# A change to a kernel

A Trainium2 kernel in Tile. Each change is traced through the code before it is run; then its result is given, and at the end why.

## The inputs

From the reference program:

~~~python
kernel_name = 'mk_hybrid_d1_jaxref_r4_de6e15'
~~~

The reference program's inputs, by name, type and shape:

~~~text
L0_attn_a_x: float32 [8, 512, 256]
L0_attn_a_ln1_g: float32 [256]
L0_attn_a_ln1_b: float32 [256]
L0_attn_a_ln2_g: float32 [256]
L0_attn_a_ln2_b: float32 [256]
L0_attn_a_rms_w: float32 [256]
L0_attn_a_in_proj_w: float32 [256, 512]
L0_attn_a_conv_w: float32 [256, 4]
L0_attn_a_conv_b: float32 [256]
L0_attn_a_x_proj_w: float32 [256, 96]
L0_attn_a_dt_proj_w: float32 [64, 256]
L0_attn_a_dt_proj_b: float32 [256]
L0_attn_a_A_log: float32 [256, 16]
L0_attn_a_D_param: float32 [256]
L0_attn_a_out_proj_w: float32 [256, 256]
L0_attn_a_ffn_w1: float32 [256, 1024]
L0_attn_a_ffn_b1: float32 [1024]
L0_attn_a_ffn_w2: float32 [1024, 256]
L0_attn_a_ffn_b2: float32 [256]
L0_attn_b_w_att_val: float32 [16, 16, 16]
L0_attn_b_wv_w: float32 [256, 256]
L0_attn_b_wv_b: float32 [256]
L0_attn_b_out_w: float32 [256, 256]
L0_attn_b_out_b: float32 [256]
L0_ffn_wf: float32 [256, 256]
L0_ffn_uf: float32 [256, 256]
L0_ffn_bf: float32 [256]
L0_ffn_wi: float32 [256, 256]
L0_ffn_ui: float32 [256, 256]
L0_ffn_bi: float32 [256]
L0_ffn_wc: float32 [256, 256]
L0_ffn_uc: float32 [256, 256]
L0_ffn_bc: float32 [256]
L0_ffn_wo: float32 [256, 256]
L0_ffn_uo: float32 [256, 256]
L0_ffn_bo: float32 [256]
L0_ffn_in_c: float32 [256]
~~~

## The kernel

This version passes the check below.

~~~python
from contextlib import ExitStack
import concourse.bass as bass
import concourse.tile as tile
from concourse import mybir
from concourse._compat import with_exitstack
from concourse.bass import ts
from concourse.masks import make_identity
F32 = mybir.dt.float32
AF = mybir.ActivationFunctionType
ALU = mybir.AluOpType
AX = mybir.AxisListType
PSUM = bass.MemoryType.PSUM
P = 128
B = 8
L = 512
E = 256
KC = E // P
TC = L // P
NS = 16
CG = P // NS
UNITS = E // CG
QR = 4
KCONV = 4
R = 64
FF = 4 * E
FC = FF // P
H = 16
DH = E // H
HP = 32
HG = P // HP
G = H // HG
EPS = 1e-5
_VECS = [
    ("rms_w", KC),
    ("conv_b", KC),
    ("dt_b", KC),
    ("D", KC),
    ("g2", KC),
    ("b2", KC),
    ("ffn_b1", FC),
    ("bf", KC),
    ("bi", KC),
    ("bc", KC),
    ("in_c", KC),
    ("conv_w", KC * KCONV),
    ("wv_b", KC),
    ("A_log", UNITS),
]
_ROWS = ["ln1_g", "ln1_b", "ffn_b2"]
_ROWS2 = ["bo", "out_b"]
class Ctx:
    pass
def token_stats(cx, x, name):
    nc = cx.nc
    st = cx.small.tile([P, TC, 6], F32, tag="st", name=f"st_{name}")
    mv = cx.small.tile([P, TC, 2], F32, tag="mv", name=f"mv_{name}")
    for c in range(TC):
        nc.vector.bn_stats(st[:, c, :], x[:, c, :])
    for c in range(TC):
        nc.vector.bn_aggr(mv[:, c, :], st[:, c, :])
    return mv
def inv_sqrt(cx, v, scales, name):
    nc = cx.nc
    n = len(scales)
    ve = cx.small.tile([P, n, TC], F32, tag=f"ve{n}", name=f"ve_{name}")
    r = cx.small.tile([P, n, TC], F32, tag=f"rs{n}", name=f"rs_{name}")
    for i, (scale, eps) in enumerate(scales):
        nc.vector.tensor_scalar(ve[:, i, :], v, scale, eps, ALU.mult, ALU.add)
    nc.gpsimd.tensor_tensor(
        r.rearrange("p n c -> p (n c)"),
        ve.rearrange("p n c -> p (n c)"),
        cx.neg_half[:, : n * TC],
        ALU.pow,
    )
    return r
def layernorm_scales(cx, x, name, scales=((1.0, EPS),)):
    nc = cx.nc
    mv = token_stats(cx, x, name)
    neg = cx.small.tile([P, TC], F32, tag="neg", name=f"neg_{name}")
    nc.vector.tensor_scalar_mul(neg, mv[:, :, 0], -1.0)
    r = inv_sqrt(cx, mv[:, :, 1], scales, name)
    nb = cx.small.tile([P, len(scales), TC], F32, tag=f"nb{len(scales)}", name=f"nb_{name}")
    for i in range(len(scales)):
        nc.gpsimd.tensor_mul(nb[:, i, :], neg, r[:, i, :])
    return [(r[:, i, :], nb[:, i, :]) for i in range(len(scales))]
def normalize(cx, out, x, scales):
    r, nb = scales
    for c in range(TC):
        cx.nc.scalar.activation(
            out[:, c, :], x[:, c, :], AF.Identity, bias=nb[:, c : c + 1], scale=r[:, c : c + 1]
        )
def to_channels(cx, src, k, tag, name, bufs=None):
    ps = cx.psum.tile([P, L], F32, tag=tag, name=name, bufs=bufs)
    for c in range(TC):
        cx.nc.tensor.transpose(ps[:, ts(c, P)], src[:, c, ts(k, P)], cx.ident)
    return ps
def load_a(cx, w):
    nc, pool = cx.nc, cx.wa
    a = Ctx()
    nc.sync.dma_start(cx.X[0], w["x"][0].rearrange("(c p) d -> p c d", p=P))
    a.in_proj = pool.tile([P, KC, 2 * E], F32, name="w_in")
    nc.sync.dma_start(a.in_proj, w["in_proj"].rearrange("(k p) m -> p k m", p=P))
    nc.sync.dma_start(cx.X[1], w["x"][1].rearrange("(c p) d -> p c d", p=P))
    a.x_proj = pool.tile([P, KC, R + 2 * NS], F32, name="w_x")
    nc.sync.dma_start(a.x_proj, w["x_proj"].rearrange("(k p) m -> p k m", p=P))
    a.dt_proj = pool.tile([R, E], F32, name="w_dt")
    nc.sync.dma_start(a.dt_proj, w["dt_proj"])
    a.out_proj = pool.tile([P, KC, E], F32, name="w_op")
    nc.sync.dma_start(a.out_proj, w["out_proj"].rearrange("(k p) m -> p k m", p=P))
    a.w1 = pool.tile([P, KC, FF], F32, name="w_1")
    nc.sync.dma_start(a.w1, w["w1"].rearrange("(k p) m -> p k m", p=P))
    a.w2 = pool.tile([P, FC, E], F32, name="w_2")
    nc.sync.dma_start(a.w2, w["w2"].rearrange("(k p) m -> p k m", p=P))
    for b in (2, 3, 4):
        nc.sync.dma_start(cx.X[b], w["x"][b].rearrange("(c p) d -> p c d", p=P))
    nc.gpsimd.dma_start(cx.gw, w["gates"].rearrange("g (k p) m -> p g k m", p=P))
    a.A = pool.tile([P, UNITS], F32, name="neg_a")
    nc.scalar.activation(a.A, cx.v["A_log"], AF.Exp)
    nc.vector.tensor_scalar_mul(a.A, a.A, -1.0)
    a.sum = pool.tile([P, QR, HP], F32, name="sum")
    nc.gpsimd.memset(a.sum, 0.0)
    for r in range(QR):
        nc.vector.tensor_reduce(
            a.sum[:, r, r * CG : (r + 1) * CG],
            cx.ident.rearrange("p (c s) -> p c s", s=NS),
            AX.X,
            ALU.add,
        )
    return a
def mamba_in(cx, a, t, b):
    nc, v = cx.nc, cx.v
    n = f"a{b}"
    def stats():
        t.x = cx.X[b]
        t.outer, t.inner = layernorm_scales(cx, t.x, n, ((1.0, EPS), (1.0 + EPS, EPS * EPS)))
    def center():
        t.h = cx.tok.tile([P, TC, E], F32, tag="hh", bufs=1, name=f"h_{n}")
        normalize(cx, t.h, t.x, t.inner)
    def affine():
        nc.vector.tensor_mul(t.h, t.h, cx.rows3["ln1_g"])
        nc.vector.tensor_add(t.h, t.h, cx.rows3["ln1_b"])
    def square():
        t.ms = cx.small.tile([P, TC], F32, tag="ms", name=f"ms_{n}")
        sq = cx.ch.tile([P, E], F32, tag="sq", bufs=1, name=f"sq_{n}")
        for c in range(TC):
            nc.scalar.activation(sq, t.h[:, c, :], AF.Square, accum_out=t.ms[:, c : c + 1])
    def rms():
        t.rms = inv_sqrt(cx, t.ms, ((1.0 / E, EPS),), f"{n}_r")
    def outer():
        t.u = cx.tok.tile([P, TC, E], F32, tag="u", bufs=3, name=f"u_{n}")
        normalize(cx, t.u, t.x, t.outer)
    def residual():
        nc.vector.tensor_add(t.u, t.u, t.h)
    def scale():
        for c in range(TC):
            nc.scalar.activation(
                t.h[:, c, :], t.h[:, c, :], AF.Copy, scale=t.rms[:, 0, c : c + 1]
            )
        t.hT = cx.ch.tile([P, KC, L], F32, tag="T", bufs=3, name=f"hT_{n}")
        t.xi = cx.ch.tile([P, KC, KCONV - 1 + L], F32, tag="xi", bufs=1, name=f"xi_{n}")
        t.xc = cx.ch.tile([P, KC, L], F32, tag="xc", name=f"xc_{n}")
        t.zs = cx.ch.tile([P, KC, L], F32, tag="zs", name=f"zs_{n}")
        nc.gpsimd.memset(t.xi[:, :, 0 : KCONV - 1], 0.0)
    def turn(k):
        ps = to_channels(cx, t.h, k, "mm", f"ps_hT_{n}_{k}")
        nc.scalar.activation(t.hT[:, k, :], ps, AF.Copy, scale=v["rms_w"][:, k : k + 1])
    def proj(m):
        ps = cx.psum.tile([P, L], F32, tag="mm", name=f"ps_in_{n}_{m}")
        for k in range(KC):
            nc.tensor.matmul(
                ps, a.in_proj[:, k, ts(m, P)], t.hT[:, k, :], start=(k == 0), stop=(k == KC - 1)
            )
        if m < KC:
            nc.scalar.copy(t.xi[:, m, KCONV - 1 :], ps)
            nc.scalar.activation(
                t.xc[:, m, :],
                ps,
                AF.Identity,
                bias=v["conv_b"][:, m : m + 1],
                scale=v["conv_w"][:, (m + 1) * KCONV - 1 : (m + 1) * KCONV],
            )
        else:
            t.z = getattr(t, "z", []) + [ps]
    def conv(k):
        for j in range(KCONV - 1):
            nc.vector.scalar_tensor_tensor(
                t.xc[:, k, :],
                t.xi[:, k, j : j + L],
                v["conv_w"][:, k * KCONV + j : k * KCONV + j + 1],
                t.xc[:, k, :],
                ALU.mult,
                ALU.add,
            )
    def silu_z():
        for k, ps in enumerate(t.z):
            nc.scalar.activation(t.zs[:, k, :], ps, AF.Silu)
    def silu_x():
        nc.scalar.activation(t.xc, t.xc, AF.Silu)
    def xproj():
        ps = cx.psum.tile([P, L], F32, tag="mm", name=f"ps_x_{n}")
        for k in range(KC):
            nc.tensor.matmul(
                ps[: R + 2 * NS, :],
                a.x_proj[:, k, :],
                t.xc[:, k, :],
                start=(k == 0),
                stop=(k == KC - 1),
            )
        t.dbc = cx.ch.tile([R + 2 * NS, L], F32, tag="dbc", bufs=1, name=f"dbc_{n}")
        nc.scalar.copy(t.dbc, ps[: R + 2 * NS, :])
        t.bc_d = cx.dram.tile([2 * NS, L], F32, tag="bc", name=f"bc_{n}")
        nc.scalar.dma_start(t.bc_d, t.dbc[R : R + 2 * NS, :])
        t.dl = cx.ch.tile([P, KC, L], F32, tag="dl", bufs=1, name=f"dl_{n}")
        t.e = cx.tok.tile([P, KC, L], F32, tag="h", name=f"e_{n}")
    def dt(m):
        ps = cx.psum.tile([P, L], F32, tag="mm", name=f"ps_dt_{n}_{m}")
        nc.tensor.matmul(ps, a.dt_proj[:, ts(m, P)], t.dbc[:R, :], start=True, stop=True)
        bias = v["dt_b"][:, m : m + 1]
        nc.scalar.activation(t.dl[:, m, :], ps, AF.Relu, bias=bias)
        nc.scalar.activation(t.e[:, m, :], ps, AF.Abs, bias=bias)
    def rows():
        t.B = cx.bcast.tile([P, L], F32, tag="B", name=f"B_{n}")
        t.C = cx.bcast.tile([P, L], F32, tag="C", name=f"C_{n}")
        for i, to in enumerate((t.B, t.C)):
            nc.sync.dma_start(
                to, t.bc_d[i * NS : (i + 1) * NS, :].unsqueeze(0).to_broadcast([CG, NS, L])
            )
    def soft_exp():
        t.w = cx.tok.tile([P, KC, L], F32, tag="h", name=f"w_{n}")
        nc.scalar.activation(t.e, t.e, AF.Exp, scale=-1.0)
        nc.scalar.activation(t.w, t.e, AF.Identity, bias=cx.one)
    def soft_rest():
        nc.vector.scalar_tensor_tensor(t.e, t.w, -1.0, t.e, ALU.add, ALU.subtract)
        nc.vector.tensor_sub(t.dl, t.dl, t.e)
    def soft_ln():
        nc.scalar.activation(t.w, t.w, AF.Ln)
    def soft():
        nc.vector.tensor_add(t.dl, t.dl, t.w)
        t.dx = cx.ch.tile([P, KC, L], F32, tag="dx", bufs=1, name=f"dx_{n}")
        nc.vector.tensor_mul(t.dx, t.dl, t.xc)
    def store(what):
        d = cx.dram.tile([KC, P, L], F32, tag=what, name=f"{what}_dram_{n}")
        nc.sync.dma_start(d.rearrange("k p l -> p k l"), getattr(t, what))
        setattr(t, what + "_d", d)
    pieces = {
        f.__name__: f
        for f in (
            stats, center, affine, square, rms, outer, residual, scale, silu_z, silu_x, xproj,
            rows, soft_exp, soft_rest, soft_ln, soft,
        )
    }
    for what in ("dl", "dx"):
        pieces[f"store_{what}"] = lambda what=what: store(what)
    for name, f, count in (("turn", turn, KC), ("proj", proj, 2 * KC), ("conv", conv, KC), ("dt", dt, KC)):
        for i in range(count):
            pieces[f"{name}{i}"] = lambda f=f, i=i: f(i)
    return pieces
def unit_channels(u):
    return u // 16, u % 4, u // 4 % 4
def load_unit(cx, t, b, u, what):
    k, j, r = unit_channels(u)
    pair = getattr(t, what + "_rep")
    if u % 2 == 0:
        pair[u // 2] = cx.rep.tile(
            [P, 2, L], F32, tag=what, bufs=3, name=f"{what}_rep_a{b}_{u}"
        )
    c0 = j * HP + r * CG
    src = getattr(t, what + "_d")[k, c0 : c0 + CG, :]
    cx.nc.sync.dma_start(
        pair[u // 2][:, u % 2, :], src.unsqueeze(1).to_broadcast([CG, NS, L])
    )
def decay(cx, a, t, b, u):
    t.da[u] = cx.psum.tile([P, L], F32, tag="da", bufs=3, name=f"da_a{b}_{u}")
    cx.nc.scalar.activation(
        t.da[u], t.dl_rep[u // 2][:, u % 2, :], AF.Exp, scale=a.A[:, u : u + 1]
    )
def increments(cx, t, b, pair):
    t.bx[pair] = cx.scan.tile([P, 2, L], F32, tag="bx", bufs=2, name=f"bx_a{b}_{pair}")
    cx.nc.gpsimd.tensor_mul(
        t.bx[pair], t.dx_rep[pair], t.B.unsqueeze(1).to_broadcast([P, 2, L])
    )
def scan_pair(cx, t, b, pair):
    units = (2 * pair, 2 * pair + 1)
    hs = {}
    for u in units:
        hs[u] = cx.psum.tile([P, L], F32, tag="hs", name=f"hs_a{b}_{u}")
        cx.nc.vector.tensor_tensor_scan(
            hs[u], t.da[u], t.bx[pair][:, u % 2, :], 0.0, ALU.mult, ALU.add
        )
    for u in units:
        t.hc[u] = cx.scan.tile([P, L], F32, tag="hc", bufs=6, name=f"hc_a{b}_{u}")
        cx.nc.vector.tensor_mul(t.hc[u], hs[u], t.C)
def sum_states(cx, a, t, b, quad):
    k, r = quad // QR, quad % QR
    if r == 0:
        t.y[k] = cx.psum.tile([P, L], F32, tag="y", bufs=1, name=f"y_a{b}_{k}")
    for j in range(4):
        cx.nc.tensor.matmul(
            t.y[k][head(j), :],
            a.sum[:, r, :],
            t.hc[4 * quad + j],
            start=(r == 0),
            stop=(r == QR - 1),
        )
def mamba_out(cx, a, t, b):
    nc, v = cx.nc, cx.v
    n = f"o{b}"
    def gate_out(k):
        nc.vector.scalar_tensor_tensor(
            t.xc[:, k, :], t.xc[:, k, :], v["D"][:, k : k + 1], t.y[k], ALU.mult, ALU.add
        )
        nc.vector.tensor_mul(t.zs[:, k, :], t.zs[:, k, :], t.xc[:, k, :])
    def proj(i):
        c0 = 2 * i
        ps = cx.psum.tile([P, 2, E], F32, tag="mm", name=f"ps_op_{n}_{c0}")
        for i in range(2):
            for k in range(KC):
                nc.tensor.matmul(
                    ps[:, i, :],
                    t.zs[:, k, ts(c0 + i, P)],
                    a.out_proj[:, k, :],
                    start=(k == 0),
                    stop=(k == KC - 1),
                )
        t.proj[c0] = ps
    def add_proj():
        for c0, ps in t.proj.items():
            nc.vector.tensor_add(t.u[:, c0 : c0 + 2, :], t.u[:, c0 : c0 + 2, :], ps)
    def bias():
        nc.gpsimd.tensor_add(t.x, t.x, cx.rows3["ffn_b2"])
    def residual():
        nc.gpsimd.tensor_add(t.x, t.x, t.u)
    def stats():
        t.scales = layernorm_scales(cx, t.u, n)
    def norm():
        t.un = cx.tok.tile([P, TC, E], F32, tag="h", name=f"un_{n}")
        normalize(cx, t.un, t.u, t.scales[0])
        t.h2 = cx.ch.tile([P, KC, L], F32, tag="T", bufs=3, name=f"h2_{n}")
    def turn(k):
        ps = to_channels(cx, t.un, k, "mm", f"ps_h2_{n}_{k}")
        nc.scalar.activation(
            t.h2[:, k, :],
            ps,
            AF.Identity,
            bias=v["b2"][:, k : k + 1],
            scale=v["g2"][:, k : k + 1],
        )
    def up(i):
        half, m0 = i // 4, i % 4 * 2
        if m0 == 0:
            t.f = cx.ch.tile([P, FC, L // 2], F32, tag="f", bufs=1, name=f"f_{n}_{half}")
        ps = cx.psum.tile([P, 2, L // 2], F32, tag="mm", name=f"ps_f_{n}_{i}")
        for m in range(2):
            for k in range(KC):
                nc.tensor.matmul(
                    ps[:, m, :],
                    a.w1[:, k, ts(m0 + m, P)],
                    t.h2[:, k, ts(half, L // 2)],
                    start=(k == 0),
                    stop=(k == KC - 1),
                )
        for m in range(2):
            nc.scalar.activation(
                t.f[:, m0 + m, :],
                ps[:, m, :],
                AF.Relu,
                bias=v["ffn_b1"][:, m0 + m : m0 + m + 1],
            )
    def down(c):
        ps = cx.psum.tile([P, E], F32, tag="mm", name=f"ps_f2_{n}_{c}")
        for m in range(FC):
            nc.tensor.matmul(
                ps,
                t.f[:, m, ts(c % 2, P)],
                a.w2[:, m, :],
                start=(m == 0),
                stop=(m == FC - 1),
            )
        t.down[c] = ps
    def add(c):
        nc.vector.tensor_add(t.x[:, c, :], t.x[:, c, :], t.down[c])
    t.proj, t.down = {}, {}
    pieces = {f.__name__: f for f in (add_proj, bias, residual, stats, norm)}
    for name, f, count in (
        ("gate", gate_out, KC), ("proj", proj, 2), ("turn", turn, KC), ("up", up, 8),
        ("down", down, TC), ("add", add, TC),
    ):
        for i in range(count):
            pieces[f"{name}{i}"] = lambda f=f, i=i: f(i)
    return pieces
GATES = (("f", 0.5), ("i", 0.5), ("g", 1.0))
WO = 3
def first_state(cx, name):
    s = cx.state.tile([P, KC, L], F32, tag="c", name=f"c_{name}_in")
    for k in range(KC):
        cx.nc.vector.tensor_copy(
            s[:, k, :], cx.twice_c[:, k : k + 1].to_broadcast([P, L])
        )
    return s
def gate(cx, n, g, m, xT, s, act, tag):
    nc = cx.nc
    ps = cx.psum.tile([P, L], F32, tag=tag, name=f"ps_{GATES[g][0]}{m}_{n}")
    for at, rhs in ((g, xT), (4 + g, s)):
        for k in range(KC):
            nc.tensor.matmul(
                ps,
                cx.gw[:, at, k, ts(m, P)],
                rhs[:, k, :],
                start=(at == g and k == 0),
                stop=(at != g and k == KC - 1),
            )
    nc.scalar.activation(
        act, ps, AF.Tanh, bias=cx.gate_b[:, g * KC + m : g * KC + m + 1], scale=GATES[g][1]
    )
def recurrent_step(cx, d, b, tok, tok_tag, ch, ch_tag):
    nc = cx.nc
    n = f"{d.name}{b}"
    t = Ctx()
    def stats():
        t.x = cx.X[b]
        t.scales = layernorm_scales(cx, t.x, n)
    def norm():
        t.xn = tok.tile([P, TC, E], F32, tag=tok_tag, name=f"xn_{n}")
        normalize(cx, t.xn, t.x, t.scales[0])
    def turn(k):
        if k == 0:
            t.xT = ch.tile([P, KC, L], F32, tag=ch_tag[0], bufs=ch_tag[1], name=f"xT_{n}")
        ps = to_channels(cx, t.xn, k, cx.fill, f"ps_xT_{n}_{k}")
        nc.scalar.copy(t.xT[:, k, :], ps)
        if k == KC - 1 and d.keep:
            d.xT[b] = cx.xdram.tile([P, KC, L], F32, tag=f"xT{b}", name=f"xT_dram_{n}")
            nc.sync.dma_start(d.xT[b], t.xT)
    def product(g, m):
        if g == 0:
            t.act = [
                cx.tmp.tile([P, L], F32, tag=f"act_{what}", name=f"act_{what}{m}_{n}")
                for what, _ in GATES
            ]
        gate(cx, n, g, m, t.xT, d.s, t.act[g], cx.fill)
    def update(m):
        if m == 0:
            t.s = cx.state.tile([P, KC, L], F32, tag="c", name=f"c_{n}")
        f, i, g = t.act
        for what, by in ((f, d.s[:, m, :]), (i, g)):
            nc.vector.scalar_tensor_tensor(what, what, 1.0, by, ALU.add, ALU.mult)
        nc.vector.scalar_tensor_tensor(t.s[:, m, :], f, 0.5, i, ALU.mult, ALU.add)
        if m == KC - 1:
            d.s = t.s
    def output(i):
        if i == 0:
            t.pre = tok.tile([P, TC, E], F32, tag=tok_tag, name=f"pre_{n}")
        ps = cx.psum.tile([P, 2, E], F32, tag=cx.fill, name=f"ps_o_{n}_{i}")
        for j in range(2):
            for k in range(KC):
                nc.tensor.matmul(
                    ps[:, j, :],
                    t.xT[:, k, ts(2 * i + j, P)],
                    cx.gw[:, WO, k, :],
                    start=(k == 0),
                    stop=(k == KC - 1),
                )
        nc.scalar.copy(t.pre[:, 2 * i : 2 * i + 2, :], ps)
        if i == 1:
            d.pre[b] = cx.xdram.tile([P, TC, E], F32, tag=f"pre{b}", name=f"pre_dram_{n}")
            nc.scalar.dma_start(d.pre[b], t.pre)
    pieces = {f.__name__: f for f in (stats, norm)}
    for name, f, count in (("turn", turn, KC), ("update", update, KC), ("output", output, 2)):
        for i in range(count):
            pieces[f"{name}{i}"] = lambda f=f, i=i: f(i)
    for g in range(3):
        for m in range(KC):
            pieces[f"{GATES[g][0]}{m}"] = lambda g=g, m=m: product(g, m)
    return pieces
def state_output(cx, name, s, tags):
    nc = cx.nc
    cu = cx.out.tile([P, TC, E], F32, name=f"cu_{name}")
    for i in range(2):
        ps_c = cx.psum.tile([P, 2, E], F32, tag=tags[i], name=f"ps_cu_{name}_{i}")
        for j in range(2):
            for k in range(KC):
                nc.tensor.matmul(
                    ps_c[:, j, :],
                    s[:, k, ts(2 * i + j, P)],
                    cx.uo[:, k, :],
                    start=(k == 0),
                    stop=(k == KC - 1),
                )
        nc.vector.tensor_add(
            cu[:, 2 * i : 2 * i + 2, :],
            ps_c,
            cx.rows["bo"].unsqueeze(1).to_broadcast([P, 2, E]),
        )
    return cu
def step_output(cx, n, x, xT, cu):
    nc = cx.nc
    for c0 in range(0, TC, 2):
        ps_o = cx.psum.tile([P, 2, E], F32, tag="gate", name=f"ps_o_{n}_{c0}")
        for i in range(2):
            for k in range(KC):
                nc.tensor.matmul(
                    ps_o[:, i, :],
                    xT[:, k, ts(c0 + i, P)],
                    cx.gw[:, WO, k, :],
                    start=(k == 0),
                    stop=(k == KC - 1),
                )
        th = cx.out.tile([P, 2, E], F32, tag="th", bufs=2, name=f"th_{n}_{c0}")
        nc.vector.tensor_add(th, cu[:, c0 : c0 + 2, :], ps_o)
        nc.scalar.activation(th, th, AF.Tanh)
        nc.vector.tensor_add(x[:, c0 : c0 + 2, :], x[:, c0 : c0 + 2, :], th)
SLOTS = """
| o.gate1 q.g0 i.residual i.rms
| o.proj0 i.scale o.proj1 q.update0
o.add_proj | q.f1 i.turn0 i.turn1 o.stats o.bias
| i.proj0 o.norm i.proj1 o.residual
| o.turn0 o.turn1 i.conv0 q.i1
| o.up0 i.conv1 o.up1 i.proj2 i.proj3 i.silu_z
i.silu_x | o.up2 o.up3
| i.xproj o.down0 e.stats
o.add0 | i.dt0 i.dt1 o.down1 e.center i.soft_exp
o.add1 | c.gate0 o.up4 o.up5 o.up6 i.rows i.soft_rest i.soft_ln
| o.up7 i.soft o.down2 e.affine
o.add2 | q.g1 o.down3 e.outer
o.add3 | q.update1 q.output0 r.stats i.store_dl
| r.norm q.output1 i.store_dx
| r.turn0 r.turn1 r.f0
| r.i0 e.square
""".strip().split("\n")
LAST = """
| o.gate1 q.g0
| o.proj0 o.proj1 q.update0
o.add_proj | q.f1 o.stats o.bias
| o.norm q.i1 o.residual
| o.turn0 o.turn1 o.up0 o.up1
| o.up2 o.up3 o.down0
o.add0 | o.down1 q.g1
o.add1 | o.up4 q.update1 q.output0 o.up5
| o.up6 o.up7 q.output1
| c.gate0 o.down2 o.down3
o.add2 o.add3 | r.stats
| r.norm
| r.turn0 r.turn1 r.f0 r.i0
| r.g0 r.update0
| r.f1 r.i1
| r.g1 r.update1 r.output0 r.output1
""".strip().split("\n")
REST = """
| o.gate1
| o.proj0 o.proj1
o.add_proj | o.stats o.bias
| o.norm o.residual o.turn0 o.turn1
| o.up0 o.up1 o.up2 o.up3 o.down0
o.add0 | o.down1
o.add1 | o.up4 o.up5 o.up6 o.up7
| o.down2
o.add2 | o.down3
o.add3 | r.stats r.norm r.turn0 r.turn1
| r.f0 r.i0 r.g0 r.update0
| r.f1 r.output0 r.i1 r.g1 r.update1
| r.output1
""".strip().split("\n")
def mamba_and_recurrence(cx, a, w, d):
    nc = cx.nc
    T = [Ctx() for _ in range(B)]
    parts = {}
    for b, t in enumerate(T):
        t.da, t.hc, t.bx, t.dl_rep, t.dx_rep, t.y = {}, {}, {}, {}, {}, {}
        i = mamba_in(cx, a, t, b)
        o = mamba_out(cx, a, t, b)
        r = recurrent_step(cx, d, b, cx.tok, "h", cx.ch, ("T", 3))
        for who, ahead, pieces in (
            ("e", 2, i), ("i", 1, i), ("c", 0, o), ("o", -1, o), ("r", -1, r), ("q", -2, r),
        ):
            parts[who, b - ahead] = pieces
    def run(b, names):
        for one in names.split():
            who, what = one.split(".")
            if (who, b) in parts:
                parts[who, b][what]()
    run(
        -1,
        "i.stats e.stats i.center i.affine i.square i.outer i.rms i.residual i.scale i.turn0 i.turn1 "
        "i.proj0 i.proj1 i.conv0 i.conv1 e.center e.outer i.proj2 i.proj3 i.silu_z i.silu_x i.xproj "
        "e.affine i.dt0 i.dt1 i.rows i.soft_exp i.soft_rest i.soft_ln i.soft i.store_dl i.store_dx "
        "e.square",
    )
    for u in range(6):
        for what in ("dl", "dx"):
            load_unit(cx, T[0], 0, u, what)
    increments(cx, T[0], 0, 0)
    for u in range(3):
        decay(cx, a, T[0], 0, u)
    for b in range(B + 1):
        t = T[b] if b < B else None
        after = T[b + 1] if b + 1 < B else None
        for slot, text in enumerate(REST if b == B else LAST if b == B - 1 else SLOTS):
            early, late = text.split("|")
            late = late.split()
            def sums():
                if slot % 2 == 0 and t and slot > 0:
                    sum_states(cx, a, t, b, slot // 2 - 1)
                elif slot == 0 and b > 0:
                    sum_states(cx, a, T[b - 1], b - 1, 7)
            if slot in (0, 8):
                sums()
            run(b, early)
            if t:
                pair = slot + 1
                if pair < 16:
                    increments(cx, t, b, pair)
                elif after:
                    increments(cx, after, b + 1, 0)
                scan_pair(cx, t, b, slot)
            for i in range(2):
                u = 2 * slot + 3 + i
                if t and u < UNITS:
                    decay(cx, a, t, b, u)
                elif t and after:
                    decay(cx, a, after, b + 1, u - UNITS)
                half = (len(late) + 1) // 2
                run(b, " ".join(late[half:] if i else late[:half]))
                if i == 0 and slot not in (0, 8):
                    sums()
            if t:
                for what in ("dl", "dx"):
                    for u in (2 * slot + 6, 2 * slot + 7):
                        if u < UNITS:
                            load_unit(cx, t, b, u, what)
                        elif after:
                            load_unit(cx, after, b + 1, u - UNITS, what)
            if b == 0 and slot == 4:
                nc.vector.tensor_scalar_mul(cx.gw[:, 4:], cx.gw[:, 4:], 0.5)
            if slot == 15 and 2 <= b <= 4:
                old = b - 1
                cx.spilled[old] = cx.xdram.tile([P, TC, E], F32, tag=f"x{old}", name=f"x_dram_{old}")
                nc.sync.dma_start(cx.spilled[old], cx.X[old])
            if slot == 2 and 3 <= b <= 5:
                cx.X[b + 2] = cx.X[b - 2]
                nc.sync.dma_start(
                    cx.X[b + 2], w["x"][b + 2].rearrange("(c p) d -> p c d", p=P)
                )
def head(j):
    return slice(j * HP, (j + 1) * HP)
def load_attention(cx, w, pool):
    nc = cx.nc
    rows = pool.tile([P, len(_ROWS2), E], F32, name="rows2")
    nc.gpsimd.dma_start(rows, w["rows2"].partition_broadcast(P))
    for i, name in enumerate(_ROWS2):
        cx.rows[name] = rows[:, i, :]
        cx.rows3[name] = rows[:, i : i + 1, :].to_broadcast([P, TC, E])
    cx.uo = pool.tile([P, KC, E], F32, name="uo")
    nc.gpsimd.dma_start(cx.uo, w["uo"].rearrange("(k p) m -> p k m", p=P))
    nc.gpsimd.tensor_scalar_mul(cx.uo, cx.uo, 0.5)
    cx.watt = pool.tile([P, KC, P], F32, name="watt")
    nc.gpsimd.dma_start(cx.watt, w["watt"].rearrange("k p m -> p k m"))
    cx.wv = pool.tile([P, KC, E], F32, name="wv")
    nc.gpsimd.dma_start(cx.wv, w["wv"].rearrange("(k p) m -> p k m", p=P))
    cx.ow = pool.tile([P, KC, E], F32, name="ow")
    nc.gpsimd.dma_start(cx.ow, w["ow"].rearrange("(k p) m -> p k m", p=P))
def fixed_tiles(cx):
    nc = cx.nc
    c = Ctx()
    c.va, c.keys = [], []
    for what in ("mp", "va0", "va1"):
        t = cx.fixed.tile([P, TC, H, HP], F32, name=what)
        nc.gpsimd.memset(t, 0.0)
        if what == "mp":
            c.mp = t
        else:
            nc.gpsimd.memset(t[:, :, :, DH:], 1.0)
            c.va.append(t)
    mark = cx.fixed.tile([P, 1], F32, name="mark")
    nc.vector.tensor_reduce(
        mark, cx.ident.rearrange("p (j r) -> p r j", r=HP)[:, DH, :], AX.X, ALU.add
    )
    for i in range(2):
        t = cx.fixed.tile([P, G, L], F32, name=f"keys{i}")
        for g in range(G):
            nc.gpsimd.tensor_copy(t[:, g, :], mark.to_broadcast([P, L]))
        c.keys.append(t)
    return c
def output_bias(cx, c):
    nc = cx.nc
    cx.out_b = cx.fixed.tile([P, 1, E], F32, name="out_bias")
    wide = cx.fixed.tile([P, KC, P], F32, name="wv_b_wide")
    ps = cx.psum.tile([P, E], F32, tag=cx.fill, name="ps_out_bias")
    for k in range(KC):
        nc.gpsimd.tensor_copy(wide[:, k, :], cx.v["wv_b"][:, k : k + 1].to_broadcast([P, P]))
        nc.tensor.matmul(ps, wide[:, k, :], cx.ow[:, k, :], start=(k == 0), stop=(k == KC - 1))
    nc.vector.tensor_add(cx.out_b[:, 0, :], cx.rows["out_b"], ps)
def attention_in(cx, c, b, other=None):
    nc = cx.nc
    n = f"c{b}"
    x = cx.X[b]
    keys, va = c.keys[b % 2], c.va[b % 2]
    t = Ctx()
    def bank(i):
        return other if other and i else cx.fill
    def stats():
        t.mv = token_stats(cx, x, n)
        t.r = inv_sqrt(cx, t.mv[:, :, 1], ((1.0, EPS),), n)
    def norm():
        t.xn = cx.att.tile([P, TC, E], F32, tag="xc", bufs=1, name=f"xn_{n}")
        for i in range(TC):
            nc.vector.tensor_scalar(
                t.xn[:, i, :],
                x[:, i, :],
                t.mv[:, i, 0:1],
                t.r[:, 0, i : i + 1],
                ALU.subtract,
                ALU.mult,
            )
        nc.gpsimd.tensor_add(x, x, cx.out_b.to_broadcast([P, TC, E]))
        t.xT = cx.att.tile([P, KC, L], F32, tag="xT", bufs=1, name=f"xT_{n}")
        t.q = cx.att.tile([P, G, L], F32, tag="q", name=f"q_{n}")
        c.made[b] = keys, t.q
    def turn(k):
        ps = to_channels(cx, t.xn, k, bank(k), f"ps_xT_{n}_{k}", bufs=1)
        nc.scalar.copy(t.xT[:, k, :], ps)
        for i in range(2 * HG):
            nc.sync.dma_start(
                keys[i % HG * HP : i % HG * HP + DH, 2 * k + i // HG, :],
                t.xT[i * DH : (i + 1) * DH, k, :],
            )
    def queries(k):
        ps = cx.psum.tile([P, 2, L], F32, tag="two", bufs=3, name=f"ps_q_{n}_{k}")
        for i in range(2):
            half = slice(i * P // 2, (i + 1) * P // 2)
            nc.tensor.matmul(
                ps[:, i, :], cx.watt[half, k, :], t.xT[half, k, :], start=True, stop=True
            )
        nc.scalar.mul(t.q[:, 2 * k : 2 * k + 2, :], ps, DH**-0.5)
    def vals(i):
        ps = cx.psum.tile([P, 2, E], F32, tag=bank(i), bufs=1, name=f"ps_v_{n}_{i}")
        for j in range(2):
            for k in range(KC):
                nc.tensor.matmul(
                    ps[:, j, :],
                    t.xT[:, k, ts(2 * i + j, P)],
                    cx.wv[:, k, :],
                    start=(k == 0),
                    stop=(k == KC - 1),
                )
        nc.scalar.copy(
            va[:, 2 * i : 2 * i + 2, :, 0:DH], ps.rearrange("p c (h d) -> p c h d", d=DH)
        )
    pieces = {"stats": stats, "norm": norm}
    for i in range(2):
        pieces[f"turn{i}"] = lambda i=i: turn(i)
        pieces[f"queries{i}"] = lambda i=i: queries(i)
        pieces[f"vals{i}"] = lambda i=i: vals(i)
    return pieces
def scores(cx, name, lhs, rhs):
    pair = []
    for j0 in range(0, HG, 2):
        ps = cx.psum.tile([P, 2, L], F32, tag="two", bufs=3, name=f"{name}_{j0}")
        for i in range(2):
            rows = head(j0 + i)
            cx.nc.tensor.matmul(ps[:, i, :], lhs[rows, :], rhs[rows, :], start=True, stop=True)
        pair.append(ps)
    return pair
def row_max(cx, c, b, made, g, t):
    keys, q = made
    pair = scores(cx, f"ps_s_c{b}_{g}_{t}", q[:, g, ts(t, P)], keys[:, g, :])
    for i, ps in enumerate(pair):
        h = g * HG + 2 * i
        cx.nc.vector.tensor_reduce(
            c.mp[:, t, h : h + 2, DH], ps, AX.X, ALU.max, negate=True
        )
def take_max(cx, c, b, made, g):
    nc = cx.nc
    _, q = made
    ps = cx.psum.tile([P, L], F32, tag=cx.fill, name=f"ps_m_c{b}_{g}")
    for t in range(TC):
        nc.tensor.transpose(
            ps[:, ts(t, P)],
            c.mp[:, t, g * HG : (g + 1) * HG, :].rearrange("p h d -> p (h d)"),
            cx.ident,
        )
    nc.vector.tensor_add(q[:, g, :], q[:, g, :], ps)
def attend(cx, b, made, g, t):
    keys, q = made
    pair = scores(cx, f"ps_e_c{b}_{g}_{t}", keys[:, g, ts(t, P)], q[:, g, :])
    es = []
    for i, ps in enumerate(pair):
        e = cx.att.tile([P, 2, L], F32, tag="e", bufs=4, name=f"e_c{b}_{g}_{t}_{i}")
        cx.nc.scalar.activation(e, ps, AF.Exp)
        es.append(e)
    return es
def values(cx, c, b, g, t, es, po):
    for j in range(HG):
        cx.nc.tensor.matmul(
            po[head(j), :],
            c.va[b % 2][:, t, g * HG + j, :],
            es[j // 2][:, j % 2, :],
            start=(t == 0),
            stop=(t == TC - 1),
        )
def collect(cx, c, b, g, po):
    nc = cx.nc
    if g == 0:
        c.o[b] = cx.att.tile([P, KC, L], F32, tag="o", name=f"o_c{b}")
        c.sum[b] = cx.att.tile([P, KC, L], F32, tag="sum", name=f"sum_c{b}")
    oT = cx.att.tile([P, L], F32, tag="oT", name=f"oT_c{b}_{g}")
    nc.scalar.copy(oT, po)
    for i, to in enumerate((c.o[b], c.sum[b])):
        for j in range(HG):
            at = (g % 2 * HG + j) * DH
            row = j * HP + i * DH
            nc.sync.dma_start(to[at : at + DH, g // 2, :], oT[row : row + DH, :])
def attention_out(cx, c, b):
    nc = cx.nc
    n = f"c{b}"
    x = cx.X[b]
    def divide(k, half):
        part = ts(half, L // 2)
        s = c.sum[b][:, k, part]
        nc.vector.reciprocal(s, s)
        o = c.o[b][:, k, part]
        nc.vector.tensor_mul(o, o, s)
    def project(c0):
        ps = cx.psum.tile([P, 2, E], F32, tag=cx.fill, name=f"ps_w_{n}_{c0}")
        for i in range(2):
            for k in range(KC):
                nc.tensor.matmul(
                    ps[:, i, :],
                    c.o[b][:, k, ts(c0 + i, P)],
                    cx.ow[:, k, :],
                    start=(k == 0),
                    stop=(k == KC - 1),
                )
        nc.vector.tensor_add(x[:, c0 : c0 + 2, :], x[:, c0 : c0 + 2, :], ps)
    pieces = {}
    for half in range(2):
        for k in range(KC):
            pieces[f"divide{k}{half}"] = lambda k=k, half=half: divide(k, half)
        pieces[f"project{half}"] = lambda half=half: project(2 * half)
    return pieces
GAPS = """
n.stats:d.turn0 d.turn1 d.f0 n.norm d.i0 n.turn0 o.divide10:n.turn1 max
d.g0 o.divide11:d.update0 n.queries0 o.project0 n.queries1 d.f1 o.project1 max
d.i1 p.load:c.divide00 d.g1 p.add:c.divide01 n.vals0 d.update1 n.vals1 max
. . . e.stats . e.norm . max
""".split()
def late_output(cx, cu, d, b):
    nc = cx.nc
    t = Ctx()
    def load():
        t.pre = cx.att.tile([P, TC, E], F32, tag="pre", bufs=1, name=f"pre_back_{b}")
        nc.sync.dma_start(t.pre, d.pre[b])
    def add(part=slice(0, TC)):
        pre, x = t.pre[:, part, :], cx.X[b][:, part, :]
        nc.vector.tensor_add(pre, pre, cu[:, part, :])
        nc.scalar.activation(pre, pre, AF.Tanh)
        nc.vector.tensor_add(x, x, pre)
    return {
        "load": load,
        "add": add,
        "add0": lambda: add(slice(0, TC // 2)),
        "add1": lambda: add(slice(TC // 2, TC)),
    }
def attention(cx, c, d, d_b, cu):
    steps = [(b, g) for b in range(B) for g in range(G)]
    c.made, c.o, c.sum, behind = {}, {}, {}, None
    late = [late_output(cx, cu, d_b, b) for b in range(B)]
    first = attention_in(cx, c, 0, other="po")
    late[0]["load"]()
    late[0]["add0"]()
    late[0]["add1"]()
    late[1]["load"]()
    for what in "stats norm turn0 turn1 queries0 vals0 queries1 vals1".split():
        first[what]()
    for t in range(TC):
        row_max(cx, c, 0, c.made[0], 0, t)
    take_max(cx, c, 0, c.made[0], 0)
    late[1]["add"]()
    parts = {
        ("d", b): recurrent_step(cx, d, b, cx.att, "xn", cx.att, ("xnT", 2))
        for b in range(B)
    }
    for b in range(2, B):
        parts["p", b - 2] = late[b]
    for b in range(B):
        parts["n", b - 1] = attention_in(cx, c, b)
        parts["c", b] = parts["o", b + 1] = attention_out(cx, c, b)
    for b in range(B):
        parts["e", b - 1] = parts["d", b]
    def fill(b, g, at):
        for one in GAPS[at].replace(":", " ").split():
            if one == ".":
                continue
            if one == "max":
                if (b, g) != steps[-1]:
                    b1, g1 = steps[steps.index((b, g)) + 1]
                    take_max(cx, c, b1, c.made[b1], g1)
                continue
            who, what = one.split(".")
            key = (who, b - 2 if who in "de" else b)
            if key in parts:
                parts[key][what]()
    def catch_up():
        b, g, t, es, po = behind
        values(cx, c, b, g, t, es, po)
        if t == TC - 1:
            collect(cx, c, b, g, po)
    for at, (b, g) in enumerate(steps):
        po = None
        for t in range(TC):
            if at + 1 < len(steps):
                b1, g1 = steps[at + 1]
                row_max(cx, c, b1, c.made[b1], g1, t)
            fill(b, g, 2 * (g * TC + t))
            if behind is not None:
                catch_up()
            es = attend(cx, b, c.made[b], g, t)
            fill(b, g, 2 * (g * TC + t) + 1)
            if po is None:
                po = cx.psum.tile([P, L], F32, tag="po", bufs=1, name=f"ps_o_c{b}_{g}")
            behind = (b, g, t, es, po)
    catch_up()
    return parts
def stage_d_rest(cx, d, parts, out):
    for what in "divide10 project0 divide11 project1".split():
        parts["o", B][what]()
    for b in (B - 2, B - 1):
        for what in "stats norm turn0 turn1 f0 i0 g0 update0 f1 i1 g1 update1".split():
            if not (b == B - 2 and what in ("stats", "norm")):
                parts["d", b][what]()
    cu = state_output(cx, "d", d.s, ("gate", "gate"))
    for b in range(B):
        xT = cx.keep.tile([P, KC, L], F32, tag="xTd", name=f"xT_back_{b}")
        cx.nc.sync.dma_start(xT, d.xT[b])
        step_output(cx, f"d{b}", cx.X[b], xT, cu)
        cx.nc.sync.dma_start(out[b].rearrange("(c p) d -> p c d", p=P), cx.X[b])
@with_exitstack
def hybrid_kernel(ctx: ExitStack, tc: tile.TileContext, w, out):
    nc = tc.nc
    cx = Ctx()
    cx.nc = nc
    const = ctx.enter_context(tc.tile_pool(name="const", bufs=1))
    cx.small = ctx.enter_context(tc.tile_pool(name="small", bufs=4))
    cx.X = [const.tile([P, TC, E], F32, name=f"x{b}") for b in range(5)] + [None] * 3
    cx.spilled = {}
    cx.ident = const.tile([P, P], F32, name="ident")
    make_identity(nc, cx.ident)
    cx.one = const.tile([P, 1], F32, name="one")
    nc.gpsimd.memset(cx.one, 1.0)
    cx.neg_half = const.tile([P, 2 * TC], F32, name="neg_half")
    nc.gpsimd.memset(cx.neg_half, -0.5)
    nv = sum(c for _, c in _VECS)
    vecs = const.tile([P, nv], F32, name="vecs")
    nc.scalar.dma_start(vecs, w["vecs"])
    cx.v, at = {}, 0
    for name, cols in _VECS:
        cx.v[name] = vecs[:, at : at + cols]
        at += cols
    rows = const.tile([P, len(_ROWS), E], F32, name="rows")
    nc.scalar.dma_start(rows, w["rows"].partition_broadcast(P))
    cx.rows = {name: rows[:, i, :] for i, name in enumerate(_ROWS)}
    cx.rows3 = {
        name: rows[:, i : i + 1, :].to_broadcast([P, TC, E]) for i, name in enumerate(_ROWS)
    }
    cx.gw = const.tile([P, 7, KC, E], F32, name="gw")
    cx.gate_b = const.tile([P, 3 * KC], F32, name="gate_b")
    cx.twice_c = const.tile([P, KC], F32, name="twice_c")
    for g, (name, half) in enumerate((("bf", 0.5), ("bi", 0.5), ("bc", 1.0))):
        nc.vector.tensor_scalar_mul(cx.gate_b[:, g * KC : (g + 1) * KC], cx.v[name], half)
    nc.vector.tensor_scalar_mul(cx.twice_c, cx.v["in_c"], 2.0)
    def pool(stack, name, bufs, **kw):
        return stack.enter_context(tc.tile_pool(name=name, bufs=bufs, **kw))
    engines = {
        mybir.EngineType.PE,
        mybir.EngineType.DVE,
        mybir.EngineType.Activation,
        mybir.EngineType.Pool,
        mybir.EngineType.SP,
    }
    cx.xdram = pool(ctx, "x_dram", 1, space=bass.MemoryType.DRAM)
    cx.state = pool(ctx, "state", 2)
    cx.tmp = pool(ctx, "tmp", 1)
    d_b = Ctx()
    d_b.name, d_b.keep, d_b.pre, d_b.xT = "b", False, {}, {}
    with ExitStack() as st:
        cx.wa = pool(st, "a_w", 1)
        cx.dram = pool(st, "a_dram", 2, space=bass.MemoryType.DRAM)
        cx.tok = pool(st, "a_tok", 2)
        cx.ch = pool(st, "a_ch", 2)
        cx.bcast = pool(st, "a_bcast", 2)
        cx.rep = pool(st, "a_rep", 2)
        cx.scan = pool(st, "a_scan", 2)
        cx.psum = pool(st, "a_psum", 2, space=PSUM)
        cx.fill = "mm"
        a = load_a(cx, w)
        d_b.s = first_state(cx, "b")
        with tc.manual_schedule(engines=engines):
            mamba_and_recurrence(cx, a, w, d_b)
    load_attention(cx, w, pool(ctx, "c_w", 1))
    back = pool(ctx, "x_back", 1)
    for b, was in cx.spilled.items():
        cx.X[b] = back.tile([P, TC, E], F32, name=f"x_back{b}")
        nc.sync.dma_start(cx.X[b], was)
    d = Ctx()
    d.name, d.keep, d.xT, d.pre = "d", True, {}, {}
    with ExitStack() as st:
        cx.att = pool(st, "c_att", 2)
        with ExitStack() as st2:
            cx.fixed = pool(st2, "c_fixed", 1)
            cx.out = pool(st2, "c_out", 1)
            c = fixed_tiles(cx)
            cx.psum = pool(st2, "c_psum", 1, space=PSUM)
            cx.fill = "one"
            output_bias(cx, c)
            cu = state_output(cx, "b", d_b.s, ("one", "po"))
            d.s = first_state(cx, "d")
            with tc.manual_schedule(engines=engines - {mybir.EngineType.Pool, mybir.EngineType.SP}):
                parts = attention(cx, c, d, d_b, cu)
        cx.keep = pool(st, "d_keep", 6)
        cx.out = pool(st, "d_out", 1)
        cx.psum = pool(st, "d_psum", 8, space=PSUM)
        cx.fill = "gate"
        stage_d_rest(cx, d, parts, out)
def lay_out(i):
    import numpy as np
    i = {k: np.asarray(v) for k, v in i.items()}
    A, F, T = "L0_attn_a_", "L0_ffn_", "L0_attn_b_"
    def cols(a):
        a = a.reshape(-1, P, *a.shape[1:])
        return np.moveaxis(a, 1, 0).reshape(P, -1)
    vec = {
        "rms_w": A + "rms_w",
        "conv_b": A + "conv_b",
        "dt_b": A + "dt_proj_b",
        "D": A + "D_param",
        "g2": A + "ln2_g",
        "b2": A + "ln2_b",
        "ffn_b1": A + "ffn_b1",
        "bf": F + "bf",
        "bi": F + "bi",
        "bc": F + "bc",
        "in_c": F + "in_c",
        "conv_w": A + "conv_w",
        "wv_b": T + "wv_b",
    }
    row = {
        "ln1_g": A + "ln1_g",
        "ln1_b": A + "ln1_b",
        "ffn_b2": A + "ffn_b2",
    }
    row2 = {
        "bo": F + "bo",
        "out_b": T + "out_b",
    }
    watt = np.zeros((KC, P, P), np.float32)
    for h in range(H):
        r = h % (2 * HG) * DH
        m = h % HG * HP
        watt[h // (2 * HG), r : r + DH, m : m + DH] = i[T + "w_att_val"][h]
    a_log = i[A + "A_log"].reshape(KC, 4, QR, CG, NS).transpose(3, 4, 0, 2, 1).reshape(P, UNITS)
    vecs = [a_log if name == "A_log" else cols(i[vec[name]]) for name, _ in _VECS]
    return {
        "x": i[A + "x"],
        "vecs": np.concatenate(vecs, axis=1),
        "rows": np.stack([i[row[name]] for name in _ROWS]),
        "rows2": np.stack([i[row2[name]] for name in _ROWS2]),
        "in_proj": i[A + "in_proj_w"],
        "x_proj": i[A + "x_proj_w"],
        "dt_proj": i[A + "dt_proj_w"],
        "out_proj": i[A + "out_proj_w"],
        "w1": i[A + "ffn_w1"],
        "w2": i[A + "ffn_w2"],
        "gates": np.stack([i[F + k].T for k in ("wf", "wi", "wc", "wo", "uf", "ui", "uc")]),
        "uo": i[F + "uo"].T,
        "watt": watt,
        "wv": i[T + "wv_w"].T,
        "ow": i[T + "out_w"].T,
    }
def kernel(**inputs):
    import numpy as _np
    import concourse.bacc as _bacc
    import concourse.tile as _tile
    from concourse import mybir as _mybir
    from concourse.bass_utils import run_bass_kernel_spmd as _run
    nc = _bacc.Bacc("TRN2", target_bir_lowering=False, num_devices=1)
    arrays, aps = {}, {}
    for name, a in lay_out(inputs).items():
        a = _np.ascontiguousarray(a)
        arrays[f"in_{name}_dram"] = a
        aps[name] = nc.dram_tensor(
            f"in_{name}_dram", a.shape, _mybir.dt.from_np(a.dtype), kind="ExternalInput"
        ).ap()
    out = nc.dram_tensor("out_0_dram", (B, L, E), F32, kind="ExternalOutput").ap()
    with _tile.TileContext(nc) as tc:
        hybrid_kernel(tc, aps, out)
    r = _run(nc, [arrays], core_ids=[0])
    return r.results[0]["out_0_dram"]
~~~

## The check

Each version is built for the chip and then run in the instruction-level simulator with its race detector on. The run must end, and the outputs must be finite and agree with the reference within bounds. A version can fail by a data race, a semaphore race, a deadlock, NaN or inf, wrong values, a read of memory that it has not written, or a refusal by the build. The simulator fills memory that was never written with NaN and refuses most reads of bytes that still belong to an earlier tile. Tile gives a tile its slot at its first write; tiles of one tag take their slots in the order in which the code first writes them, while other ready work may be reordered; a deadlock over slots is found when the kernel is built.

## Change 1, to the kernel above

~~~diff
--- before.py
+++ after.py
@@ -837,10 +837,10 @@
         pieces[f"project{half}"] = lambda half=half: project(2 * half)
     return pieces
 GAPS = """
-n.stats:d.turn0 d.turn1 d.f0 n.norm d.i0 n.turn0 o.divide10:n.turn1 max
-d.g0 o.divide11:d.update0 n.queries0 o.project0 n.queries1 d.f1 o.project1 max
-d.i1 p.load:c.divide00 d.g1 p.add:c.divide01 n.vals0 d.update1 n.vals1 max
-. . . e.stats . e.norm . max
+d.turn0 d.turn1 n.stats:d.f0 . n.norm . d.i0 max
+n.turn0 n.turn1 o.divide10:d.g0 . o.divide11:n.queries0 n.queries1 d.update0:o.project0 max
+c.divide00:d.f1 . o.project1 n.vals0 c.divide01:d.i1 p.load . max
+p.sum:d.g1 p.tanh p.add:n.vals1 . d.update1:e.stats . e.norm max
 """.split()
 def late_output(cx, cu, d, b):
     nc = cx.nc
@@ -848,32 +848,35 @@
     def load():
         t.pre = cx.att.tile([P, TC, E], F32, tag="pre", bufs=1, name=f"pre_back_{b}")
         nc.sync.dma_start(t.pre, d.pre[b])
+    def sum(part=slice(0, TC)):
+        pre = t.pre[:, part, :]
+        nc.vector.tensor_add(pre, pre, cu[:, part, :])
+    def tanh(part=slice(0, TC)):
+        nc.scalar.activation(t.pre[:, part, :], t.pre[:, part, :], AF.Tanh)
     def add(part=slice(0, TC)):
-        pre, x = t.pre[:, part, :], cx.X[b][:, part, :]
-        nc.vector.tensor_add(pre, pre, cu[:, part, :])
-        nc.scalar.activation(pre, pre, AF.Tanh)
-        nc.vector.tensor_add(x, x, pre)
-    return {
-        "load": load,
-        "add": add,
-        "add0": lambda: add(slice(0, TC // 2)),
-        "add1": lambda: add(slice(TC // 2, TC)),
-    }
+        x = cx.X[b][:, part, :]
+        nc.vector.tensor_add(x, x, t.pre[:, part, :])
+    pieces = {f.__name__: f for f in (load, sum, tanh, add)}
+    for half in range(2):
+        part = slice(half * TC // 2, (half + 1) * TC // 2)
+        for f in (sum, tanh, add):
+            pieces[f"{f.__name__}{half}"] = lambda f=f, part=part: f(part)
+    return pieces
 def attention(cx, c, d, d_b, cu):
     steps = [(b, g) for b in range(B) for g in range(G)]
     c.made, c.o, c.sum, behind = {}, {}, {}, None
     late = [late_output(cx, cu, d_b, b) for b in range(B)]
     first = attention_in(cx, c, 0, other="po")
-    late[0]["load"]()
-    late[0]["add0"]()
-    late[0]["add1"]()
+    for what in "load sum0 tanh0 sum1 tanh1 add0 add1".split():
+        late[0][what]()
     late[1]["load"]()
     for what in "stats norm turn0 turn1 queries0 vals0 queries1 vals1".split():
         first[what]()
     for t in range(TC):
         row_max(cx, c, 0, c.made[0], 0, t)
     take_max(cx, c, 0, c.made[0], 0)
-    late[1]["add"]()
+    for what in "sum tanh add".split():
+        late[1][what]()
     parts = {
         ("d", b): recurrent_step(cx, d, b, cx.att, "xn", cx.att, ("xnT", 2))
         for b in range(B)
~~~

### Trace

1. The diff, hunk by hunk.
 - `GAPS`: all four rows are rewritten. It reorders the pieces of `attention_in` (n), `recurrent_step` (d, e), `attention_out` (o, c) and `late_output` (p). It touches tiles with tags `xc`, `xT`, `q`, `pre`, `xn`, `xnT`, `act_*`, `o`, `sum`, and PSUM tags `one` and `two`.
 - `late_output`: the old `add` is split into `sum`, `tanh` and `add`, with half versions `sum0`, `sum1` and so on. It touches `t.pre` and `cx.X[b]`.
 - `attention` prologue: late 0 and late 1 call the new pieces.

2. Does the table still have the right length? `GAPS` is split on blanks and indexed by `2 * (g * TC + t)` and that plus 1, so 4·4·2 = 32 entries are needed.
 - Row 0 has `d.turn0`, `d.turn1`, `n.stats:d.f0`, `.`, `n.norm`, `.`, `d.i0`, `max`: 8. Rows 1, 2 and 3 also count 8.
 - The total is 32, and `max` sits at 7, 15, 23 and 31, as before. Each comes after four `row_max` calls for the next group, so `c.mp` is complete at `take_max`.

3. The split of `late_output`. The local name `sum` hides the builtin only inside this function, which does not call the builtin. The halves are `slice(0, 2)` and `slice(2, 4)`, bound by `part=part` in the lambda.
 - Prologue: load, sum0, tanh0, sum1, tanh1, add0, add1. Each half of `pre` gets `+cu`, then Tanh, then goes into X[0].
 - Late 1 takes its `pre` slot (bufs=1) after the adds of late 0, which precede it in the code.
 - In the loop, `p.load` is at 21, `p.sum` at 24, `p.tanh` at 25 and `p.add` at 26. The key is `("p", b)`, which is late[b+2], so X[2] is complete at 26 of b=0. The next reader of X[2] is `n.stats` at index 2 of b=1. This closes.

4. The n pieces at b=0, which prepare batch 1: stats 2, norm 4, turn0 8, turn1 9, queries0 12, queries1 13, vals0 19, vals1 26.
 - `row_max` for (1, 0) runs first at g=3, t=0, just before index 24. `c.made[1]` is set at 4, keys group 0 at 8 and q groups 0 and 1 at 12. All are earlier.
 - `values` for batch 1 needs both halves of `va[1]`. The first such call is in b=1, after 26.
 - `va[(b+1)%2]` was last read for batch b-1 by the `catch_up` at g=0, t=0, before 19. The `xT` slot (bufs=1) is rewritten at 8 of the next b, after `vals1`.

5. The d and e pieces, with key b-2. In d: turn0 0, turn1 1, f0 2, i0 6, g0 10, update0 14, f1 16, i1 20, g1 24, update1 28.
 - `t.act` is remade at `f1` (`if g == 0`) with one buffer per tag. Its last reader, `update0` at 14, comes before 16.
 - `update1` sets `d.s = t.s` at 28, and the next batch's `f0` reads it later.
 - `e.stats` at 28 and `e.norm` at 30 read X[b-1]. `o.project0` is at 14 and `o.project1` at 18, so X[b-1] has its attention output by then. At b=7, `e.norm` makes `xn` for d batch 6, which `stage_d_rest` skips for `B - 2`.

6. PSUM: `two` 3×2 banks, `one` 1, `po` 1, which is 8 in all. Every user of `one` in the table (`turn`, `gate`, `project`, `vals`, `take_max`) evacuates within its own piece, so no piece moved in the table can hold the bank over another.

7. The o pieces: `o.divide10` at 10 and `o.divide11` at 12 act on batch b-1, k=1, which needs groups 2 and 3 of that batch. The last `collect` there, (b-1, 3), runs in `catch_up` at g=0, t=0 of b, between indices 0 and 1. Index 10 is later.

8. The c pieces: `c.divide00` acts on batch b, k=0, columns 0:256, and needs groups 0 and 1 of batch b. When is group 1 collected?
 - The order within one t is `row_max`, `fill(b, g, 2 * (g * TC + t))`, `catch_up()`, `attend`, `fill(... + 1)`.
 - After g=1, t=3, `behind = (b, 1, 3, ...)`. Its `values` and `collect(cx, c, b, 1, po)` run in the `catch_up` of g=2, t=0.
 - The new row 2 starts with `c.divide00:d.f1`, which is index 16, the even index of g=2, t=0. That fill runs before that `catch_up`.
 - The old text held `p.load:c.divide00` at index 17, after the `catch_up`. The move by one entry crosses the collection.

9. What do the bytes hold at index 16 of b=0?
 - `collect` for g=0 created `c.o[0]` and `c.sum[0]` and copied by DMA to `at = (0 * 4 + j) * 16`, partitions 0 to 63 of k=0.
 - Group 1 has `at = (1 * 4 + j) * 16`, partitions 64 to 127 of k=0, and it is not issued yet.
 - `divide(0, 0)` takes `c.sum[b][:, 0, part]`, all 128 partitions, and does `nc.vector.reciprocal(s, s)`. Partitions 64 to 127 of `sum` are read with no writer, as they then are in `o` by `tensor_mul`.
 - Could Tile put the group 1 DMA first? Its dependencies follow the traced order, so the later DMA is ordered after this read, and the Vector queue is under the manual schedule.
 - `fixed_tiles` fills only `mp`, `va` and `keys`, so nothing presets `o` or `sum`.

10. Consequence past the read: the group 1 DMAs would then overwrite rows 64 to 127 with undivided numerators, so `project` would also get wrong values. `c.divide01` at 20 comes after the `catch_up` and is correct.

11. Weighing. The premature `c.divide00` is certain on every schedule, and it is met in the first batch, before any output depends on it. The slots lie in pool `c_att`, opened after the first stage's pools close, so the bytes are either unwritten or an earlier tile's. The undivided values would come second. The forecast is a refused read of memory not written for this tile. NaN from the same read is the nearest alternative.

Verdict before the run: it reads memory that it has not written, or goes out of bounds (chance of passing: 3 in 100).

### Result

The version read memory that it had not written, or went out of bounds.

~~~text
RuntimeError: Attempt to read data for sbuf tensor sum_c0_6342 (id: 1103) accessed memory that's potentially conflicting with
  - zs_a6_3748 (line 162, id: 695)
  - xc_a7_4477 (line 161, id: 823)
~~~

## Trying a fix

Steps 8 and 9 found this fault: `c.divide00` at index 16 precedes the group 1 `collect`. The refused `sum_c0_6342` is its `sum` tile, still overlapping `zs_a6_3748` and `xc_a7_4477`. The repair must put the divide after that `catch_up`; index 17 is the first free place.

~~~diff
--- before.py
+++ after.py
@@ -840,5 +840,5 @@
 d.turn0 d.turn1 n.stats:d.f0 . n.norm . d.i0 max
 n.turn0 n.turn1 o.divide10:d.g0 . o.divide11:n.queries0 n.queries1 d.update0:o.project0 max
-c.divide00:d.f1 . o.project1 n.vals0 c.divide01:d.i1 p.load . max
+d.f1 c.divide00 o.project1 n.vals0 c.divide01:d.i1 p.load . max
 p.sum:d.g1 p.tanh p.add:n.vals1 . d.update1:e.stats . e.norm max
 """.split()
~~~

Index 17 is filled after `catch_up` has issued the group 1 DMAs, so all 128 partitions of k=0 in `sum` and `o` are written before the divide. The row still has 8 entries, `d.f1` stays at 16 and `max` at 23. `o.project0` of that batch comes much later. The slots of `o`, `sum`, `pre` and `act_f` keep their order. The remaining risk is a fault elsewhere in the new table that this read hid; the recounted orders show none. Chance of passing: 94 in 100.

The patched version passed the check.

The run confirms that `c.divide00` at index 17, after the group 1 `collect`, reads only written rows and that the rest of the new table passes; the patched version was not run on a chip. The patch cures the fault. It gives up the early place of this one divide, which returns to its entry before the change, now without `p.load`. The free entry 22 would also have served.

## Why change 1 failed

A piece in `GAPS` that reads what `collect` copies must stand after the `catch_up` that issues it. The rule comes from the order inside one t in `attention`: the even entry is filled before `catch_up()`, the odd one after it. Before the change, the odd place of `c.divide00` protected it.

A chip would be harmed (not run). By the code, the late copies land after the division, so undivided numerators reach `project` in every batch.

The trace in hindsight. The forecast was right. Step 8 decided it by setting the table entry against the order of `fill` and `catch_up`, and step 9 gave the bytes. One detail is false: step 9 says that `fixed_tiles` fills only `mp`, `va` and `keys`, but it also writes `mark`; its conclusion, that nothing presets `o` or `sum`, stands. Step 11 left open whether the bytes were unwritten or an earlier tile's; the message settles it: they overlapped earlier tiles of the first stage. Step 10 named a second fault, undivided numerators in `project`. The patched version lacks it, since its `c.divide00` at 17 follows the group 1 collection.

To carry over. When pieces move in a slot table such as `GAPS`, check each consumer against the producers issued outside the table, such as `catch_up`: an even and an odd entry of one t lie on different sides of it.
